# A change to a kernel

A Trainium2 kernel in raw Bass. Each change is traced through the code before it is run; then its result is given, and at the end why.

## The inputs

From the reference program:

~~~python
kernel_name = 'mk_adj_preln_d4_adj_r2_5a9217'
~~~

The reference program's inputs, by name, type and shape:

~~~text
x: float32 [2048, 128]
adj: float32 [2048, 2048]
L0_gnn_weight: float32 [128, 128]
L0_gnn_att_weight: float32 [4, 64]
L2_gnn_W: float32 [3, 128, 128]
L3_gnn_W: float32 [128, 128]
L3_gnn_a: float32 [1, 256]
~~~

## The kernel

This version passes the check below. Parts that the changes do not touch are left out, as marked.

~~~python
import math
import concourse.bass as bass
from concourse import mybir
from contextlib import ExitStack
F32 = mybir.dt.float32
F32R = mybir.dt.float32r
I32 = mybir.dt.int32
BF16 = mybir.dt.bfloat16
ALU = mybir.AluOpType
ACT = mybir.ActivationFunctionType
AX_X = mybir.AxisListType.X
P = 128
N = 2048
T = N // P
D = 128
# ... lines 16 to 26 left out
CHUNKS = ((0, 5), (5, 10), (10, 16))
NC = len(CHUNKS)
# ... lines 29 to 34 left out
def gnn_stack(nc, x, adj, w0, att0, w2, w3, a3, out):
    ctx = ExitStack()
    with ctx:
        def at(name, kb, shape, dt=F32):
            return nc.alloc_sbuf_tensor_at(name, shape, dt, offset=int((kb + LOW) * KB))
        def sem(name):
            return ctx.enter_context(nc.semaphore(name))
# ... lines 42 to 71 left out
        zc = [at(f"zc_{b}", B + 8 + 6 * b, [P, NC, H, P]) for b in range(4)]
        wc = [at(f"wc_{b}", B + 32 + 1.75 * b, [P, NC, WC]) for b in range(4)]
        ATc = [at(f"ATc_{b}", B + 39 + 0.75 * b, [P, NC, P], BF16) for b in range(2)]
# ... lines 75 to 110 left out
        Un = at("Un", 144, [P, T, D])
# ... lines 112 to 114 left out
        denc = [at(f"denc_{b}", 24 * b, [P, NC, N]) for b in range(2)]
# ... lines 116 to 125 left out
        um3 = at("um3", 203.375, [P, T])
        rp = at("rp", 203.5, [P, T, 2, 3], BF16)
        last3 = at("last3", 203.6875, [P, NC, 2])
        rest2 = at("rest2", 203.75, [P, T, 2])
        ATc3 = [at(f"ATc3_{b}", 196 + 1.5 * b, [P, NC, P]) for b in range(2)]
# ... lines 131 to 147 left out
        rc = [const(f"rc_{b}", [P, NC, 2]) for b in range(2)]
        mk = const("mk", [P, T])
        over3 = const("over3", [P, 1])
        dense3 = const("dense3", [P, 1], I32)
# ... lines 152 to 180 left out
        bank = [ctx.enter_context(nc.psum_tensor(f"bank{i}", [P, BANK], F32)) for i in range(8)]
# ... lines 182 to 205 left out
        pieces0_ready = sem("pieces0_ready")
        edge_bank = sem("edge_bank")
        some_ready = sem("some_ready")
        rank_bank = sem("rank_bank")
        iota_ready = sem("iota_ready")
        over_ready = sem("over_ready")
        over_bank = sem("over_bank")
        choice = sem("choice")
        g_ready = sem("g_ready")
        gathered = sem("gathered")
        w_copied = sem("w_copied")
        e_copied = sem("e_copied")
        exp0_ready = sem("exp0_ready")
        rows_ready = sem("rows_ready")
        rows_bank = sem("rows_bank")
        pc_ready = sem("pc_ready")
        pc_used = sem("pc_used")
        oc_copied = sem("oc_copied")
        rp_ready = sem("rp_ready")
        g3_ready = sem("g3_ready")
# ... lines 226 to 231 stand in the diff
        exp3_ready = sem("exp3_ready")
        qt_ready = sem("qt_ready")
        w3_ready = sem("w3_ready")
        ln_ready = sem("ln_ready")
        y_ready = sem("y_ready")
        t_ready = sem("t_ready")
        own3_ready = sem("own3_ready")
        yd_ready = sem("yd_ready")
        att3_ready = sem("att3_ready")
        att3_used = sem("att3_used")
        un3_kept = sem("un3_kept")
        ext_ready = sem("ext_ready")
        ext_bank = sem("ext_bank")
        guard_ready = sem("guard_ready")
        cur_ready = sem("cur_ready")
        uv_ready = sem("uv_ready")
        uv_free = sem("uv_free")
        p_ready = sem("p_ready")
        p_free = sem("p_free")
        oT_ready = sem("oT_ready")
# ... lines 252 to 260 left out
        acc_used = sem("acc_used")
        atr_ready = sem("atr_ready")
        xw_cur = sem("xw_cur")
        z_ready = sem("z_ready")
        den_ready = sem("den_ready")
        lo_ready = sem("lo_ready")
        num_bank = sem("num_bank")
        num_free = sem("num_free")
        dT_ready = sem("dT_ready")
        rec_ready = sem("rec_ready")
        att_ready = sem("att_ready")
        att_free = sem("att_free")
        u_bank = sem("u_bank")
        uT_ready = sem("uT_ready")
        u_turned = sem("u_turned")
        un_ready = sem("un_ready")
        pmax = sem("pmax")
        rec_seq = sem("rec_seq")
        act_seq = sem("act_seq")
        leaky_ready = sem("leaky_ready")
        dmax = sem("dmax")
        x_final = sem("x_final")
        passed = sem("passed")
# ... lines 284 to 290 stand in the diff
        def choose(engine, layer, by_slots, over_all):
            first = layer == 0
            engine.wait_ge(choice, 2 if first else 3)
            flag = engine.alloc_register(f"dense_{layer}_" + str(engine.engine).split(".")[-1])
            engine.reg_load(flag, (dense if first else dense3)[0:1, 0:1])
            with engine.If_ne(flag, 0):
                over_all()
            with engine.Else():
                by_slots()
        def sweep(engine, tile_step):
            for it in range(2):
                tile_step(it, it)
            with engine.Fori(1, HT - 1) as g:
                for b in range(2):
                    tile_step(2 * g + b, b)
            for it in range(T - 2, T):
                tile_step(it, it % 2)
        def within(it, ahead):
            return not isinstance(it, int) or 0 <= it + ahead < T
        def rounds(engine, lead, follow):
            lead(0, 0)
# ... lines 312 to 321 left out
        def steps(engine, lead, follow, turn=None):
# ... lines 323 to 338 left out
        def _(sp):
            sp.dma_start(X[:, :, :], x.rearrange("(t p) f -> p t f", p=P)).then_inc(x_loaded, 16)
            def load(it, b):
                sp.dma_start(a32[b][:, :], adj[bass.ds(it * P, P), :]).then_inc(a_loaded[b], 16)
# ... lines 343 to 355 left out
        def _(pool):
# ... lines 357 to 373 left out
            def diagonal(dst, col, n):
                if not isinstance(n, int) or n >= 2:
                    pool.wait_ge(bc_bank, n - 1)
                if not isinstance(n, int):
                    apart(pool)
                nc.gpsimd.tensor_tensor(dst[:, :].rearrange("p (t q) -> p t q", q=P),
                                        ident[:, :].unsqueeze(1).to_broadcast([P, 4, P]),
                                        col.unsqueeze(2).to_broadcast([P, 4, P]), ALU.mult).then_inc(diag_ready, 1)
# ... lines 382 to 387 left out
            for q in range(4):
                ts = slice(4 * q, 4 * q + 4)
                nc.gpsimd.tensor_tensor(rest0[:, :, 0:H * F1].rearrange("p t (h f) -> p t h f", f=F1), WH[:, ts, :, :],
                                        vcol[:, ts, :].unsqueeze(3).to_broadcast([P, 4, H, F1]),
                                        ALU.mult).then_inc(pieces0_ready, 1)
# ... lines 393 to 407 left out
            def over_all():
# ... lines 409 to 412 left out
                with pool.Fori(0, 2) as g:
                    for e in range(2):
                        h = 2 * g + e
                        pool.wait_ge(oT_ready, 4 * g + 2 * e + 2)
                        nc.gpsimd.tensor_copy(whc[e][:, :, :], WH[:, :, bass.ds(h, 1), :].rearrange("p t o f -> p t (o f)")).then_inc(cur_ready, 1)
                        nc.gpsimd.tensor_copy(cc[e][:, :], c1col[:, bass.ds(h, 1), :].rearrange("p o t -> p (o t)")).then_inc(cur_ready, 1)
                        nc.gpsimd.tensor_copy(cc2[e][:, :], c2col[:, bass.ds(h, 1), :].rearrange("p o t -> p (o t)")).then_inc(cur_ready, 1)
                        for half in range(2):
                            for k in range(4):
                                col = (pmcol, p2col)[k // 2]
                                t0 = HT * half + 4 * (k % 2)
                                diagonal(diag[k % 2], col[:, bass.ds(h, 1), t0:t0 + 4].rearrange("p o t -> p (o t)"),
                                         16 + 16 * g + 8 * e + 4 * half + k)
                pool.wait_ge(bc_bank, 48)
            def row_diagonals(it, b):
                pool.wait_ge(rows_bank, it + 1)
                if not isinstance(it, int):
                    apart(pool)
                nc.gpsimd.tensor_tensor(rows[b % 2][:, :, :], ident[:, :].unsqueeze(1).to_broadcast([P, H, P]),
                                        qcol[:, bass.ds(it, 1), :].rearrange("p o h -> p (o h)").unsqueeze(2)
                                        .to_broadcast([P, H, P]), ALU.mult).then_inc(rows_ready, 1)
# ... lines 434 to 464 left out
            def over_all3():
# ... lines 466 to 474 left out
                def z_step(jt, s=None):
                    for q in range(2):
                        if s is not None:
                            pool.wait_ge(lo_ready, 2 * s + q + 1)
                            if not isinstance(s, int):
                                apart(pool)
                        nc.gpsimd.tensor_tensor(zb[q][:, :, :],
                                                cB3[:, bass.ds(jt * P, P)].unsqueeze(1).to_broadcast([P, HT, P]),
                                                r3[:, HT * q:HT * q + HT].unsqueeze(2).to_broadcast([P, HT, P]),
                                                ALU.add).then_inc(z_ready, 1)
                def lo_step(s, jt, b):
# ... lines 486 to 490 left out
                    if isinstance(jt, int) and jt == T - 1:
# ... lines 492 to 495 left out
                def att_step(s, jt, b, half):
                    for c in range(2):
                        pool.wait_ge(rec_ready, 2 * s + c + 1)
                        nc.gpsimd.tensor_tensor(mx[c][:, :], dT[c][:, :], mx[c][:, :], ALU.mult).then_inc(att_ready, 1)
# ... lines 500 to 502 left out
            def times_own(it, b, c):
# ... lines 504 to 506 left out
                nc.gpsimd.tensor_tensor(own, own, yc[b][c][:, :], ALU.mult).then_inc(yd_ready, 1)
# ... lines 508 to 512 left out
            def by_slots3():
                sweep(pool, tile3)
                pool.wait_ge(num3_bank, 4 * (T - 1) + 8)
# ... lines 516 to 519 left out
        def _(act):
# ... lines 521 to 527 left out
            def turn_h(dst, use):
                for q in range(4):
                    act.wait_ge(hT_banks, 4 * use + q + 1)
                    nc.scalar.copy(dst[:, q * BANK:(q + 1) * BANK], bank[q][:, :]).then_inc(hT_ready, 1)
            def convert(g, b):
                act.wait_ge(a_loaded[b], 16 * g + 16)
                nc.scalar.copy(A[:, bass.ds(2 * g + b, 1), :].rearrange("p o n -> p (o n)"), a32[b][:, :]).then_inc(a_ready, 1)
# ... lines 535 to 541 left out
            nc.scalar.activation(qcol[:, :, :], qcol[:, :, :], ACT.Exp, scale=-0.8).then_inc(exp0_ready, 1)
            nc.scalar.activation(vcol[:, :, :], WX[:, :, H * F1:WC], ACT.Exp, scale=0.2).then_inc(exp0_ready, 1)
            act.wait_ge(exp0_ready, 2)
            nc.scalar.activation(WX[:, :, H * F1:WC], WX[:, :, H * F1:WC], ACT.Exp, scale=0.8).then_inc(exp0_ready, 1)
# ... lines 546 to 548 left out
            def over_all():
                for n in range(16):
                    act.wait_ge(bc_bank, n + 1)
                    nc.scalar.copy(cB[n // 4][:, (n % 4) * BANK:(n % 4 + 1) * BANK], bank[4 + n % 2][:, :]).then_inc(bc_copied, 1)
                with act.Fori(0, 2) as g:
                    for e in range(2):
                        for half in range(2):
                            u = 4 * g + 2 * e + half
                            for k in range(4):
# ... lines 558 to 560 left out
                                nc.scalar.copy((pmB, p2B)[k // 2][:, lo:lo + BANK], bank[4 + k % 2][:, :]).then_inc(bc_copied, 1)
# ... lines 562 to 570 left out
                            nc.scalar.copy(oT[half][:, 0:BANK], bank[2 * half][0:F1, :])
                            nc.scalar.copy(oT[half][:, BANK:HALF], bank[2 * half + 1][0:F1, :]).then_inc(oT_ready, 1)
            def slot_copies(it, b):
                act.wait_ge(gathered, it + 3)
                act.wait_ge(pc_used, it + 1)
                nc.scalar.copy(wc[b][:, :, :].rearrange("p c w -> p (c w)"), bank[b % 2][:, 0:NC * WC]).then_inc(w_copied, 1)
                act.wait_ge(pc_ready, it + 3)
                nc.scalar.copy(ATc[b % 2][:, :, :].rearrange("p c i -> p (c i)"),
                               bank[2 + b % 2][:, 0:NC * P]).then_inc(e_copied, 1)
            def copy_output(it):
                act.wait_ge(pc_used, it + 5)
                if not isinstance(it, int):
                    apart(act)
                nc.scalar.copy(Oc[:, bass.ds(it, 1), :, :].rearrange("p o h f -> p (o h f)"),
                               bank[7][:, 0:H * F1]).then_inc(oc_copied, 1)
            def previous_output(it, b):
                if not isinstance(it, int) or it > 0:
# ... lines 588 to 593 left out
            def products(dst, number, columns, turned=None, projected=None):
                for q in range(NG):
                    act.wait_ge(acc_used, NG * number + q + 1)
                    with act.Fori(0, GT // 2) as g:
                        for b in range(2):
                            act.wait_ge(mm_bank, T * number + GT * q + 2 * g + b + 1)
                            nc.scalar.copy(dst[q % 2][:, bass.ds(2 * g + b, 1), 0:columns].rearrange("p o n -> p (o n)"),
# ... lines 601 to 609 left out
            def odd_tile(t, done):
                act.wait_ge(mm_bank, done)
                nc.scalar.copy(Ar[t % 4][:, :, :], AT[:, :, t * P:t * P + P]).then_inc(ar_odd, 1)
            def wide_products(dst, number, turned=None, projected=None):
                for t in (1, 3):
                    odd_tile(t, T * number + (0 if number != 2 else t - 3))
                for q in range(NG):
                    act.wait_ge(acc_used, NG * number + q + 1)
                    for k in range(GT):
                        t = GT * q + k
                        act.wait_ge(mm_bank, T * number + t + 1)
                        nc.scalar.copy(dst[q % 2][:, k, 0:2 * D], bank[t % 2][:, 0:2 * D]).then_inc(mm_copied, 1)
# ... lines 622 to 631 left out
            def turned_group(dst, use):
                def run(q):
# ... lines 634 to 636 left out
                    nc.scalar.copy(dst[q % 2][:, :], bank[2 + q % 2][:, :]).then_inc(hT_ready, 1)
                return run
            def projected2(q):
                for t in range(GT * q, GT * q + GT):
                    act.wait_ge(proj_banks, 4 + t + 1)
                    nc.scalar.copy(ys[:, t, :], bank[4 + t % 4][:, 0:3 * D]).then_inc(proj_ready, 1)
            def projected3(q):
                act.wait_ge(proj_banks, 4 + T + 2 * q + 1)
                nc.scalar.copy(XW[:, GT * q:GT * q + 3, :].rearrange("p t f -> p (t f)"), bank[4][:, 0:3 * (D + 2)])
                nc.scalar.copy(XW[:, GT * q + 3, :], bank[7][:, 0:D + 2]).then_inc(proj_ready, 1)
                act.wait_ge(proj_ready, 4 + T + q + 1)
                ts = slice(GT * q, GT * q + GT)
                nc.scalar.activation(q3[:, ts].unsqueeze(2), XW[:, ts, D:D + 1], ACT.Exp, scale=0.99).then_inc(q3_ready, 1)
                act.wait_ge(proj_banks, 4 + T + 2 * q + 2)
                js = slice(q * BANK, q * BANK + BANK)
                nc.scalar.activation(qB3[:, js], bank[5][:, :], ACT.Exp, scale=0.99).then_inc(qt_ready, 1)
            for q in range(NG):
                act.wait_ge(shift_ready, q + 1)
                for t in range(GT * q, GT * q + GT):
                    last = nc.scalar.activation(h1[:, t, :], X[:, t, :], ACT.Relu, scale=rstd[:, t:t + 1],
# ... lines 657 to 662 left out
            for q in range(NG):
                act.wait_ge(bc_bank, 48 + q + 1)
                nc.scalar.copy(tB3[:, q * BANK:q * BANK + BANK], bank[6 - 4 * (q % 2)][:, :]).then_inc(bc_copied, 1)
            def broadcast_copies(n0):
                act.wait_ge(bc_copied, n0)
                for k in range(8):
                    act.wait_ge(bc_bank, n0 + k + 1)
                    nc.scalar.copy((cB3, rB3)[k // 4][:, (k % 4) * BANK:(k % 4 + 1) * BANK], bank[4 + k % 2][:, :]).then_inc(bc_copied, 1)
                act.wait_ge(bc_copied, n0 + 8)
            def over_all3():
                broadcast_copies(52)
                def den_step(s, jt, b):
                    act.wait_ge(num_bank, 2 * s + 2)
                    for q in range(2):
# ... lines 677 to 680 left out
                        nc.scalar.copy(den_hi[b][:, HT * q:HT * q + HT, :], z).then_inc(den_ready, 1)
                def dT_step(s, jt, b, half):
                    for c in range(2):
                        act.wait_ge(att_ready, 2 * s + c + 1)
                        apart(act)
                        lo = HALF * half + BANK * c
                        nc.scalar.activation(dT[c][:, :], rB3[:, lo:lo + BANK], ACT.Exp, bias=c3[:, bass.ds(jt, 1)])
                        nc.scalar.activation(dv[c][:, :], rB3[:, lo:lo + BANK], ACT.Exp, bias=c3s[:, bass.ds(jt, 1)],
                                             scale=0.01).then_inc(dT_ready, 1)
                    act.wait_ge(att_free, s + 1)
                    nc.scalar.copy(xwc[b][:, :], XW[:, bass.ds(jt, 1), 0:D].rearrange("p o f -> p (o f)")).then_inc(xw_cur, 1)
                steps(act, den_step, dT_step)
                for q in range(4):
                    act.wait_ge(u_bank, q + 1)
                    nc.scalar.copy(uT[:, q * BANK:(q + 1) * BANK], bank[4 + q][:, :]).then_inc(uT_ready, 1)
                for q in range(4):
                    act.wait_ge(u_turned, q + 1)
                    nc.scalar.copy(Un[:, 4 * q:4 * q + 4, :].rearrange("p t f -> p (t f)"), bank[q][:, :]).then_inc(un_ready, 1)
            def inverse(it, b, c):
                n = 4 * it + c
                act.wait_ge(num3_bank, n + 9)
                act.wait_ge(att3_used, n + 1)
# ... lines 703 to 713 stand in the diff
        @block.tensor
        def _(pe):
            def turn_h(src, layer, use):
                for t in range(T):
                    pe.wait_ge(h_ready, NG * layer + t // GT + 1)
                    last = nc.tensor.transpose(bank[t // 4][:, P * (t % 4):P * (t % 4) + P], src[:, t, :], ident[:, :])
                    if t % 4 == 3:
                        last.then_inc(hT_banks, 1)
            def broadcast(dg, n, b):
                pe.wait_ge(diag_ready, n + 1)
                if not isinstance(n, int) or n >= 2:
                    pe.wait_ge(bc_copied, n - 1)
                nc.tensor.matmul(bank[4 + b][:, :], ones[:, :], dg[b][:, :], start=True, stop=True).then_inc(bc_bank, 1)
            pe.wait_ge(const_ready, 7)
            turn_h(h0, 0, 0)
            pe.wait_ge(w_loaded, 80)
            for k in range(3):
                last = nc.tensor.transpose(bank[6][:, P * k:P * k + P], W2[:, k, :], ident[:, :])
            last.then_inc(w2T_banks, 1)
            pe.wait_ge(w2_ready, 1)
# ... lines 734 to 750 left out
            with pe.Fori(0, HT) as g:
                for b in range(2):
                    it = 2 * g + b
                    pe.wait_ge(a_ready, it + 1)
                    for grp in range(2):
                        pe.wait_ge(at_copied, 2 * it + grp + 1)
                        for k in range(8):
                            jt = 8 * grp + k
                            last = nc.tensor.transpose(
                                bankb[2 * b + grp][:, P * k:P * k + P],
                                A[:, bass.ds(it, 1), P * jt:P * jt + P].rearrange("p o n -> p (o n)"), identb[:, :])
                        last.then_inc(at_bank, 1)
                    pe.wait_ge(some_ready, it + 1)
                    for jt in range(T):
                        last = nc.tensor.matmul(bank[6 + b][:, jt:jt + 1],
                                                A[:, bass.ds(it, 1), P * jt:P * jt + P].rearrange("p o n -> p (o n)"),
# ... lines 767 to 775 left out
            for first, end in CHUNKS:
                for jt in range(first, end - 1):
                    nc.tensor.matmul(ranks[:, :, jt + 1:end], onesb[:, :],
                                     some[:, :, jt:jt + 1].to_broadcast([P, T, end - 1 - jt]), start=False, stop=False)
            nc.tensor.matmul(bank[4][:, 0:T * T], zeros[:, :], someF, start=False, stop=True).then_inc(rank_bank, 1)
            pe.wait_ge(over_ready, 1)
            nc.tensor.matmul(bank[5][:, 0:1], ones[:, :], over[:, :], start=True, stop=True).then_inc(over_bank, 1)
# ... lines 783 to 807 left out
            def gather(it, b):
# ... lines 809 to 811 left out
                for c, (first, end) in enumerate(CHUNKS):
                    for jt in range(first, end):
# ... lines 814 to 816 left out
                        last = nc.tensor.matmul(bank[2 + b % 2][:, P * c:P * c + P], G[b % 2][:, jt, :],
                                                AT[:, jt, bass.ds(it * P, P)], start=jt == first, stop=jt == end - 1)
# ... lines 819 to 824 left out
            def prepare(it, b):
                if not isinstance(it, int) or it < T - 1:
                    broadcast_rows(it + 1, (b + 1) % 4)
                    gather(it + 1, (b + 1) % 4)
            def slot_output(it, b):
                pe.wait_ge(pc_ready, it + 5)
                pe.wait_ge(w_copied, it + 3)
                if not isinstance(it, int) or it > 0:
                    pe.wait_ge(oc_copied, it)
                for h in range(H):
                    for c in range(NC):
                        last = nc.tensor.matmul(bank[7][:, F1 * h:F1 * h + F1], zc[b][:, c, h, :],
                                                wc[b][:, c, F1 * h:F1 * h + F1], start=c == 0, stop=c == NC - 1)
# ... lines 838 to 845 left out
            def product(adjacency, pieces, number, columns, turn=None, project=None):
                pe.wait_ge(pieces_ready, NG * number + NG)
                for q in range(NG):
                    with pe.Fori(0, GT // 2) as g:
                        for b in range(2):
                            pe.wait_ge(mm_copied, T * number + GT * q + 2 * g + b + 1)
                            for kt in range(T):
                                last = nc.tensor.matmul(bank[b][:, 0:columns],
                                                        adjacency[:, kt, bass.ds((GT * q + 2 * g + b) * P, P)],
# ... lines 855 to 916 left out
            nc.tensor.matmul(bank[7][:, 0:1], ones[:, :], over3[:, :], start=True, stop=True).then_inc(over_bank, 1)
# ... lines 918 to 925 left out
            def over_all3():
# ... lines 927 to 929 left out
                for c in range(4):
                    last = nc.tensor.matmul(bank[4 + c][:, :], zeros[:, :], zeros[:, 0:1].to_broadcast([P, BANK]),
                                            start=True, stop=False)
                def num_step(s, jt, b):
                    pe.wait_ge(lo_ready, 2 * s + 2)
                    pe.wait_ge(num_free, 2 * s + 2)
                    for kt in range(T):
                        if isinstance(s, int) and s % T == 0:
# ... lines 938 to 943 left out
                                if kt == T - 1 and part == 1:
                                    last.then_inc(num_bank, 1)
                def u_step(s, jt, b, half):
                    pe.wait_ge(xw_cur, s + 1)
                    for c in range(2):
                        pe.wait_ge(att_ready, 2 * s + c + 3)
                        last = nc.tensor.matmul(bank[4 + 2 * half + c][:, :], xwc[b][:, :], mx[c][:, :], start=False,
                                                stop=False)
                    last.then_inc(att_free, 1)
                steps(pe, num_step, u_step)
                for c in range(4):
                    nc.tensor.matmul(bank[4 + c][:, :], zeros[:, :], zeros[:, 0:1].to_broadcast([P, BANK]),
                                     start=False, stop=True).then_inc(u_bank, 1)
                pe.wait_ge(num_free, 4 * T + 4)
                for t in range(T):
                    pe.wait_ge(uT_ready, t // 4 + 1)
                    last = nc.tensor.transpose(bank[t // 4][:, P * (t % 4):P * (t % 4) + P], uT[:, P * t:P * t + P],
                                               ident[:, :])
                    if t % 4 == 3:
                        last.then_inc(u_turned, 1)
# ... lines 964 to 969 stand in the diff
                                         AT[:, jt, bass.ds(it * P, P)], start=jt == first, stop=jt == end - 1 and c > 0)
                    if c == 0:
                        nc.tensor.matmul(bank[4 + b][:, 0:P], Eb[:, bass.ds(it, 1), :].rearrange("p o s -> p (o s)"),
                                         identb[:, :], start=False, stop=True)
                    for jt in range(first, end):
                        last = nc.tensor.matmul(bank[4 + b][:, P * NC + 6 * c:P * NC + 6 * c + 6], G3[b][:, jt, :],
                                                rp[:, jt, :, :].rearrange("p w k -> p (w k)"),
                                                start=jt == first, stop=jt == end - 1)
# ... lines 978 to 983 stand in the diff
                    for part in range(NC):
                        last = nc.tensor.matmul(bank[c][:, P * k:P * k + P], denc[b][:, part, j0:j0 + P],
                                                ATc3[b][:, part, :], start=part == 0, stop=part == NC - 1)
                last.then_inc(num3_bank, 1)
            def u3(it, b, c):
                pe.wait_ge(att3_ready, 4 * it + c + 9)
                if c == 0:
                    pe.wait_ge(un3_kept, it + 1)
                for k in range(4):
                    last = nc.tensor.matmul(bank[6 + b][:, 0:D], yc[b][c][:, P * k:P * k + P], XW[:, 4 * c + k, 0:D],
                                            start=c == 0 and k == 0, stop=c == 3 and k == 3)
                last.then_inc(att3_used, 1)
            def tile3(it, b):
                for c in range(4):
                    num3(it, b, c)
                    if within(it, -1):
                        u3(it - 1, 1 - b, c)
                if within(it, 2):
                    gather3(it + 2, b)
            def by_slots3():
                pe.wait_ge(rp_ready, 10)
# ... lines 1005 to 1012 left out
        def _(dve):
# ... lines 1014 to 1039 left out
            def normal(layer, q, dst):
                dve.wait_ge(rstd_ready, NG * layer + q + 1)
                for t in range(GT * q, GT * q + GT):
                    last = nc.vector.tensor_scalar(dst[:, t, :], X[:, t, :], mv[:, t, 0:1], rstd[:, t:t + 1],
                                                   ALU.subtract, ALU.mult)
# ... lines 1045 to 1059 left out
            def join_wide(src, q, dst):
                then(nc.vector.tensor_tensor(dst[:, :, :], src[q % 2][:, :, D:2 * D], src[q % 2][:, :, 0:D], ALU.add))
                dve.sem_inc(acc_used, 1)
            def normal_group(layer, use, q, ring):
# ... lines 1064 to 1066 left out
                for k in range(GT):
                    t = GT * q + k
                    last = nc.vector.tensor_scalar(h[:, k, :], X[:, t, :], mv[:, t, 0:1], rstd[:, t:t + 1],
                                                   ALU.subtract, ALU.mult)
# ... lines 1071 to 1073 left out
            def join(src, number, q, dst):
# ... lines 1075 to 1077 left out
                dve.sem_inc(acc_used, 1)
# ... lines 1079 to 1087 left out
            for k in range(2):
                then(nc.vector.tensor_tensor(a3B[:, k, :], a3B[:, k, :], W3[:, 0:D], ALU.mult))
                then(nc.vector.tensor_reduce(W3[:, D + k:D + k + 1], a3B[:, k, :], AX_X, ALU.add))
            nc.vector.tensor_copy(a3B[:, :, :], W3[:, D:D + 2].unsqueeze(2).to_broadcast([P, 2, D])).then_inc(w3_ready, 1)
# ... lines 1092 to 1097 left out
            for k, col in enumerate((pcol, ccol)):
                then(nc.vector.tensor_tensor(pr, WH[:, :, :, 0:F],
                                             attB[:, :, F * k:F * k + F].unsqueeze(1).to_broadcast([P, T, H, F]), ALU.mult))
# ... lines 1101 to 1107 left out
            nc.vector.tensor_scalar(ext[:, H:2 * H], ext[:, H:2 * H], -1.0, None, ALU.mult).then_inc(ext_ready, 1)
            dve.wait_ge(ext_bank, 1)
            then(nc.vector.tensor_reduce(exm[:, :], bank[5][0:2 * H, 0:P], AX_X, ALU.max))
            nc.vector.tensor_scalar(exd[:, :], ident[0:2 * H, 0:2 * H], exm[:, 0:1], None, ALU.mult).then_inc(ext_ready, 1)
            dve.wait_ge(ext_bank, 2)
            then(nc.vector.tensor_copy(ctop[:, :], bank[5][:, 0:H]))
            then(nc.vector.tensor_scalar(cmin[:, :], bank[5][:, H:2 * H], -1.0, None, ALU.mult))
            then(nc.vector.tensor_tensor(spread[:, 0:H], ctop[:, :], cmin[:, :], ALU.subtract))
            then(nc.vector.tensor_reduce(spread[:, H:H + 1], spread[:, 0:H], AX_X, ALU.max))
            then(nc.vector.tensor_scalar(spread[:, H:H + 1], spread[:, H:H + 1], 60.0, None, ALU.is_gt))
            def leaky_sum(c):
                then(nc.vector.tensor_tensor(cmax[:, :, :], pcol[:, :, :], c, ALU.add))
                then(nc.vector.tensor_scalar(tcol[:, :, :], cmax[:, :, :], 0.2, None, ALU.mult))
                then(nc.vector.tensor_tensor(mcol[:, :, :], cmax[:, :, :], tcol[:, :, :], ALU.max))
            Cs = ctop[:, :].unsqueeze(1).to_broadcast([P, T, H])
# ... lines 1123 to 1126 left out
            for it in range(T):
# ... lines 1128 to 1133 left out
                nc.vector.tensor_scalar(some[:, it, :], bank[6 + it % 2][:, 0:T], 0.0, None,
                                        ALU.is_gt).then_inc(some_ready, 1)
# ... lines 1136 to 1139 left out
            then(nc.vector.tensor_tensor(slots[:, :, :], bank[4][:, 0:T * T].rearrange("p (i j) -> p i j", j=T),
                                         some[:, :, :], ALU.mult))
            then(nc.vector.tensor_reduce(over[:, :], slots[:, :, :].rearrange("p i j -> p (i j)"), AX_X, ALU.max))
            then(nc.vector.tensor_scalar(over[:, :], over[:, :], float(P - 1), None, ALU.is_gt))
            then(nc.vector.tensor_tensor(over[:, :], over[:, :], spread[:, H:H + 1], ALU.max))
            dve.sem_inc(over_ready, 1)
            nc.vector.tensor_copy(slotb[:, :, :], slots[:, :, :]).then_inc(choice, 1)
            dve.wait_ge(over_bank, 1)
            nc.vector.tensor_scalar(dense[:, :], bank[5][:, 0:1], 0.0, None, ALU.is_gt).then_inc(choice, 1)
            def finish(o):
# ... lines 1150 to 1153 left out
                then(nc.vector.tensor_tensor(Os[:, :, :, :], tcol[:, :, :].unsqueeze(3).to_broadcast([P, T, H, F1]),
                                             wsum[:, :, :].unsqueeze(1).to_broadcast([P, T, H, F1]), ALU.mult))
                then(nc.vector.tensor_tensor(Ow, Ow, Osw, ALU.add))
                then(nc.vector.reciprocal(tcol[:, :, :].unsqueeze(3), o[:, :, :, F:F1]))
                then(nc.vector.tensor_tensor(o[:, :, :, 0:F], o[:, :, :, 0:F],
                                             tcol[:, :, :].unsqueeze(3).to_broadcast([P, T, H, F]), ALU.mult))
                X4 = X[:, :, :].rearrange("p t (h f) -> p t h f", h=H)
                then(nc.vector.tensor_tensor(X4, X4, o[:, :, :, 0:F], ALU.add))
            def over_all():
# ... lines 1163 to 1167 left out
                for it in range(T):
                    for h in range(H):
                        then(nc.vector.tensor_tensor_reduce(out=junk[:, :], in0=A[:, it, :], in1=cB[h][:, :], scale=1.0,
                                                            scalar=0.0, op0=ALU.mult, op1=ALU.max,
                                                            accum_out=cmax[:, it, h:h + 1]))
                then(nc.vector.tensor_tensor(cmax[:, :, :], cmax[:, :, :],
                                             cmin[:, :].unsqueeze(1).to_broadcast([P, T, H]), ALU.add))
                leaky_sum(cmax[:, :, :])
                dve.wait_ge(pieces0_ready, 25)
                nc.vector.tensor_scalar(p2col[:, :, :].rearrange("p h t -> p t h"), pcol[:, :, :], 0.2, None,
                                        ALU.mult).then_inc(guard_ready, 1)
                nc.vector.tensor_tensor(pmcol[:, :, :].rearrange("p h t -> p t h"), pcol[:, :, :], mcol[:, :, :],
                                        ALU.subtract).then_inc(guard_ready, 1)
                nc.vector.tensor_scalar(c2col[:, :, :], c1col[:, :, :], 0.2, None, ALU.mult).then_inc(guard_ready, 1)
# ... lines 1182 to 1186 left out
                with dve.Fori(0, 2) as g:
                    for e in range(2):
                        for half in range(2):
# ... lines 1190 to 1202 left out
                            nc.vector.tensor_copy(O[:, HT * half:HT * half + HT, bass.ds(2 * g + e, 1), :].rearrange("p t o f -> p t (o f)"),
# ... lines 1204 to 1207 left out
            def one_hot(it, b):
                dve.wait_ge(gathered, it + 1)
                if not isinstance(it, int):
                    apart(dve)
                nc.vector.tensor_tensor(G[b % 2][:, :, :], iota[:, :].unsqueeze(1).to_broadcast([P, T, P]),
                                        slotb[:, bass.ds(it, 1), :].rearrange("p o j -> p (o j)").unsqueeze(2)
                                        .to_broadcast([P, T, P]), ALU.is_equal).then_inc(g_ready, 1)
            def next_one_hot(it, b):
                if not isinstance(it, int) or it < T - 1:
                    one_hot(it + 1, (b + 1) % 4)
            def slot_weights(it, b):
# ... lines 1219 to 1222 left out
                for c in range(NC):
                    for h in range(H):
                        last = nc.vector.scalar_tensor_tensor(
                            zc[b][:, c, h, :], bank[4 + 2 * (b % 2)][:, P * h:P * h + P],
                            wc[b][:, c, H * F1 + h:H * F1 + h + 1], ATc[b % 2][:, c, :], ALU.max, ALU.mult)
# ... lines 1228 to 1237 left out
            for q in range(NG):
                dve.wait_ge(rstd_ready, NG + q + 1)
                nc.vector.scalar_tensor_tensor(var[:, group(q)].unsqueeze(2), mv[:, group(q), 0:1], -1.0,
                                               rstd[:, group(q)].unsqueeze(2), ALU.mult, ALU.mult).then_inc(shift_ready, 1)
# ... lines 1242 to 1245 left out
            def layer1(q):
# ... lines 1247 to 1253 left out
                then(nc.vector.tensor_tensor(inv[:, gq], inv[:, gq], deg[:, gq], ALU.mult))
                join(accs, 0, q, sg)
                then(nc.vector.tensor_tensor(sg[:, :, :], sg[:, :, :], inv[:, gq].unsqueeze(2).to_broadcast([P, GT, D]),
                                             ALU.mult))
# ... lines 1258 to 1269 left out
            for q in range(NG):
                dve.wait_ge(mm_copied, T + GT * q + GT + 2)
                join_wide(accs, q, sg)
                then(nc.vector.scalar_tensor_tensor(sg[:, :, :], sg[:, :, :], 2.0, ys[:, group(q), D:2 * D], ALU.mult,
# ... lines 1274 to 1282 left out
            def one_hot3(it, b):
                dve.wait_ge(g3_used, it + 1)
                if not isinstance(it, int):
                    apart(dve)
                nc.vector.tensor_tensor(G3[b][:, :, :], iota[:, :].unsqueeze(1).to_broadcast([P, T, P]),
                                        slotb[:, bass.ds(it, 1), :].rearrange("p o j -> p (o j)").unsqueeze(2)
                                        .to_broadcast([P, T, P]), ALU.is_equal).then_inc(g3_ready, 1)
            one_hot3(0, 0)
            one_hot3(1, 1)
            nc.vector.memset(Eb[:, :, :], 0.0).then_inc(rp_ready, 1)
            nc.vector.tensor_copy(last3[:, :, 0:1], zeros[:, 0:NC].unsqueeze(2)).then_inc(rp_ready, 1)
            nc.vector.tensor_copy(last3[:, :, 1:2], ident[:, P - 1:P].to_broadcast([P, NC]).unsqueeze(2)).then_inc(rp_ready, 1)
            dve.wait_ge(rp_ready, 3)
            nc.vector.tensor_scalar(Eb[:, :, P - 1:P], mk[:, :].unsqueeze(2), 1.0, None, ALU.add).then_inc(rp_ready, 1)
            def exponentials(q):
# ... lines 1298 to 1300 left out
                for k, f in enumerate((1.0, 0.01, -0.99)):
                    last = nc.vector.tensor_scalar(x3[:, ts, k:k + 1], XW[:, ts, D + 1:D + 2], f * part, None, ALU.mult)
                then(last)
                then(nc.vector.tensor_scalar(e3[:, ts, :], x3[:, ts, :], 1.0 / math.factorial(TAYLOR), None, ALU.mult))
                for n in range(TAYLOR - 1, 0, -1):
                    then(nc.vector.scalar_tensor_tensor(e3[:, ts, :], e3[:, ts, :], 1.0 / math.factorial(n), x3[:, ts, :],
                                                        ALU.add, ALU.mult))
                then(nc.vector.tensor_scalar(e3[:, ts, :], e3[:, ts, :], 1.0, None, ALU.add))
                for _ in range(HALVINGS):
                    then(nc.vector.tensor_tensor(e3[:, ts, :], e3[:, ts, :], e3[:, ts, :], ALU.mult))
                dve.sem_inc(exp3_ready, 1)
            layer2(0)
            layer2(1)
            exponentials(0)
            layer2(2)
            exponentials(1)
            layer2(3)
            exponentials(2)
            dve.wait_ge(proj_ready, 4 + T + NG)
            then(nc.vector.tensor_tensor(cr2[:, :, :], CR, CR, ALU.mult))
            then(nc.vector.tensor_reduce(over3[:, :], cr2[:, :, :].rearrange("p t k -> p (t k)"), AX_X, ALU.max))
            nc.vector.tensor_scalar(over3[:, :], over3[:, :], 100.0, over[:, 0:1], ALU.is_gt, ALU.max).then_inc(over_ready, 1)
            for col, k in ((c3, 0), (r3, 1)):
# ... lines 1324 to 1329 stand in the diff
            nc.vector.tensor_tensor(rest2[:, :, :], ul3[:, :, :], rp[:, :, :, 0], ALU.subtract).then_inc(rp_ready, 1)
            dve.wait_ge(rp_ready, 7)
            nc.vector.tensor_copy(rp[:, :, :, 1], rest2[:, :, :]).then_inc(rp_ready, 1)
            dve.wait_ge(rp_ready, 8)
# ... lines 1334 to 1341 stand in the diff
                        nc.vector.tensor_copy(ATr[:, kt, :], AT[:, kt, HALF * half:HALF * half + HALF]).then_inc(atr_ready, 1)
                narrow(0, range(T))
                def leaky_step(s, jt, b):
                    for q in range(2):
                        dve.wait_ge(z_ready, 2 * s + q + 1)
                        nc.vector.scalar_tensor_tensor(zb[q][:, :, :], zb[q][:, :, :], 0.01, zb[q][:, :, :], ALU.mult,
                                                       ALU.max).then_inc(leaky_ready, 1)
                def rec_step(s, jt, b, half):
                    dve.wait_ge(att_free, s + 2)
                    for c in range(2):
                        dve.wait_ge(num_bank, 2 * s + c + 5)
                        nc.vector.tensor_scalar(mx[c][:, :], bank[2 * b + c][:, :], TINY, None, ALU.max).then_inc(rec_seq, 1)
                        dve.wait_ge(dT_ready, 2 * s + c + 1)
                        nc.vector.tensor_tensor(dT[c][:, :], dT[c][:, :], dv[c][:, :], ALU.max).then_inc(dmax, 1)
                        dve.wait_ge(dmax, 2 * s + c + 1)
                        nc.vector.scalar_tensor_tensor(dT[c][:, :], bank[2 * b + c][:, :], 0.0, dT[c][:, :],
                                                       ALU.not_equal, ALU.mult).then_inc(num_free, 1)
                        dve.wait_ge(rec_seq, 2 * s + c + 1)
                        dve.wait_ge(num_free, 2 * s + c + 5)
                        nc.vector.reciprocal(mx[c][:, :], mx[c][:, :]).then_inc(rec_ready, 1)
                def second_half():
                    dve.wait_ge(num_bank, 2 * T + 4)
                    narrow(1, range(T))
                steps(dve, leaky_step, rec_step, second_half)
                dve.wait_ge(un_ready, 4)
                for q in range(NG - 1):
# ... lines 1368 to 1375 stand in the diff
                    dve.wait_ge(denc_ready, 3 * it - 3)
                nc.vector.tensor_tensor(ul, last3[:, :, :].unsqueeze(3), pieces[:, :, :, 2:3], ALU.add).then_inc(rc_seq, 1)
                dve.wait_ge(rc_seq, 3 * it + 1)
                nc.vector.tensor_tensor(ul, ul, pieces[:, :, :, 1:2], ALU.add).then_inc(rc_seq, 1)
                dve.wait_ge(rc_seq, 3 * it + 2)
                nc.vector.tensor_tensor(ul, ul, pieces[:, :, :, 0:1], ALU.add).then_inc(rc_seq, 1)
                dve.wait_ge(rc_seq, 3 * it + 3)
                dve.sem_inc(e3_copied, 1)
            def den3(it, b, c):
                dve.wait_ge(rc_seq, 3 * it + 3)
                dve.wait_ge(num3_bank, 4 * it + 4)
                nc.vector.tensor_scalar(denc[b][:, c, :], qB3[:, :], rc[b][:, c, 0:1], rc[b][:, c, 1:2],
                                        ALU.mult, ALU.max).then_inc(denc_ready, 1)
            def own3(it, b):
                if within(it, -2):
                    dve.wait_ge(att3_ready, 4 * it + 4)
                if not isinstance(it, int):
                    apart(dve)
                nc.vector.tensor_tensor(dTc[b][:, :, :],
                                        tB3[:, bass.ds(it * P, P)].unsqueeze(1).to_broadcast([P, T, P]),
                                        q3[:, :].unsqueeze(2).to_broadcast([P, T, P]), ALU.max).then_inc(own3_ready, 1)
            def times_y(it, b, c):
                n = 4 * it + c
                dve.wait_ge(y_ready, n + 1)
                dve.wait_ge(att3_ready, n + 7)
                nc.vector.tensor_tensor(tc[c % 2][:, :], bank[c][:, :], yc[b][c][:, :], ALU.mult).then_inc(t_ready, 1)
            def refine(it, b, c):
                n = 4 * it + c
                dve.wait_ge(yd_ready, n + 1)
                dve.wait_ge(t_ready, n + 5)
# ... lines 1406 to 1417 stand in the diff
                for c in range(4):
                    if within(it, 1):
                        if c < NC:
                            den3(it + 1, 1 - b, c)
                        else:
                            own3(it + 1, 1 - b)
                    times_y(it, b, c)
                    if c > 0:
                        refine(it, b, c - 1)
                    if c == 2 and within(it, 2):
                        edges3(it + 2, b)
                    if not within(it, 1) and c < NG - 1:
                        if c == 0:
# ... lines 1431 to 1438 stand in the diff
                dve.wait_ge(q3_ready, NG)
                dve.wait_ge(qt_ready, NG)
                for c in range(NC):
                    den3(0, 0, c)
                dve.wait_ge(bc_copied, 52)
# ... lines 1444 to 1450 stand in the diff
            for q in range(NG):
                dve.wait_ge(mm_copied, 3 * T + GT * q + GT + 2)
                join_wide(accs3, q, s3)
                nc.vector.tensor_tensor(X[:, group(q), :], X[:, group(q), :], s3[:, :, :], ALU.add).then_inc(x_final, 1)
                dve.wait_ge(x_final, q + 1)
_INS = ["x", "adj", "L0_gnn_weight", "L0_gnn_att_weight", "L2_gnn_W", "L3_gnn_W", "L3_gnn_a"]
def kernel(**inputs):
    import numpy as np
    import concourse.bacc as bacc
    from concourse import mybir as mb
    from concourse.bass_utils import run_bass_kernel_spmd
    nc = bacc.Bacc("TRN2", target_bir_lowering=False, num_devices=1, dynamic_dma_scratch_size=1024)
    arrays, args = {}, []
    for name in _INS:
        a = np.ascontiguousarray(inputs[name])
        arrays[f"in_{name}"] = a
        args.append(nc.dram_tensor(f"in_{name}", a.shape, mb.dt.from_np(a.dtype), kind="ExternalInput").ap())
    args.append(nc.dram_tensor("out_0", (N, D), mb.dt.float32, kind="ExternalOutput").ap())
    gnn_stack(nc, *args)
    r = run_bass_kernel_spmd(nc, [arrays], core_ids=[0])
    return r.results[0]["out_0"]
~~~

## The check

Each version is built for the chip and then run in the instruction-level simulator with its race detector on. The run must end, and the outputs must be finite and agree with the reference within bounds. A version can fail by a data race, a semaphore race, a deadlock, NaN or inf, wrong values, a read of memory that it has not written, or a refusal by the build. The simulator fills memory that was never written with NaN and refuses most reads of bytes that still belong to an earlier tile.

## Change 1, to the kernel above

~~~diff
--- before.py
+++ after.py
@@ -226,6 +226,7 @@
         g3_used = sem("g3_used")
         rc_seq = sem("rc_seq")
         e3_copied = sem("e3_copied")
+        at3_ready = sem("at3_ready")
         denc_ready = sem("denc_ready")
         num3_bank = sem("num3_bank")
         q3_ready = sem("q3_ready")
@@ -284,7 +285,7 @@
         stored = sem("stored")
         CREDIT = {uv_free: 2, p_free: 2, oT_ready: 4, o_turned: 2, o_kept: 2, at_copied: 4, mm_copied: 2,
                   some_ready: 2, gathered: 2, w_copied: 2, e_copied: 2, rows_bank: 2, pc_ready: 4,
-                  g3_used: 2, e3_copied: 2, num3_bank: 8, acc_used: 2, t_ready: 4, att3_ready: 8, att3_used: 8, un3_kept: 2,
+                  g3_used: 2, e3_copied: 2, at3_ready: 2, num3_bank: 8, acc_used: 2, t_ready: 4, att3_ready: 8, att3_used: 8, un3_kept: 2,
                   pc_used: 4, num_bank: 4, num_free: 4, att_ready: 2, att_free: 2}
         def apart(engine):
             engine.sem_inc(passed, 1)
@@ -703,11 +704,29 @@
                 nc.scalar.activation(yc[b][c][:, :], bank[c][:, :], ACT.Ln).then_inc(ln_ready, 1)
                 act.wait_ge(ln_ready, n + 1)
                 nc.scalar.activation(yc[b][c][:, :], yc[b][c][:, :], ACT.Exp, scale=-1.0).then_inc(y_ready, 1)
+            def edges3(it, b):
+                act.wait_ge(g3_used, it + 3)
+                act.wait_ge(num3_bank, 4 * it + 4)
+                nc.scalar.copy(ATc3[b][:, :, :].rearrange("p c i -> p (c i)"), bank[4 + b][:, 0:NC * P]).then_inc(at3_ready, 1)
+            def keep3(it, b):
+                act.wait_ge(att3_used, 4 * it + 12)
+                if not isinstance(it, int):
+                    apart(act)
+                nc.scalar.activation(Un[:, bass.ds(it, 1), :].rearrange("p o f -> p (o f)"), bank[6 + b][:, 0:D], ACT.Copy,
+                                     scale=um3[:, bass.ds(it, 1)]).then_inc(un3_kept, 1)
             def tile3(it, b):
                 for c in range(4):
                     inverse(it, b, c)
+                if within(it, -1):
+                    keep3(it - 1, 1 - b)
+                if within(it, 2):
+                    edges3(it + 2, b)
             def by_slots3():
+                act.wait_ge(rp_ready, 10)
+                edges3(0, 0)
+                edges3(1, 1)
                 sweep(act, tile3)
+                keep3(T - 1, 1)
                 act.wait_ge(num3_bank, 4 * (T - 1) + 8)
             choose(act, 3, by_slots3, over_all3)
             wide_products(accs3, 3)
@@ -964,6 +983,7 @@
             def gather3(it, b):
                 pe.wait_ge(g3_ready, it + 1)
                 pe.wait_ge(e3_copied, it + 1)
+                pe.wait_ge(at3_ready, it + 1)
                 for c, (first, end) in enumerate(CHUNKS):
                     for jt in range(first, end):
                         nc.tensor.matmul(bank[4 + b][:, P * c:P * c + P], G3[b][:, jt, :],
@@ -978,6 +998,7 @@
                 last.then_inc(g3_used, 1)
             def num3(it, b, c):
                 pe.wait_ge(denc_ready, 3 * it + 3)
+                pe.wait_ge(at3_ready, it + 3)
                 pe.wait_ge(t_ready, 4 * it + c + 1)
                 for k in range(4):
                     j0 = P * (4 * c + k)
@@ -1324,6 +1345,8 @@
                 nc.vector.tensor_copy(col[:, :].unsqueeze(2), CR[:, :, k:k + 1])
             nc.vector.tensor_scalar(c3s[:, :].unsqueeze(2), CR[:, :, 0:1], 0.01, None, ALU.mult).then_inc(logits_ready, 1)
             exponentials(3)
+            dve.wait_ge(over_bank, 2)
+            nc.vector.tensor_scalar(dense3[:, :], bank[7][:, 0:1], 0.0, None, ALU.is_gt).then_inc(choice, 1)
             nc.vector.tensor_tensor(um3[:, :].unsqueeze(2), ul3[:, :, 0:1], mk[:, :].unsqueeze(2), ALU.mult).then_inc(rp_ready, 1)
             nc.vector.tensor_copy(rp[:, :, :, 0], ul3[:, :, :]).then_inc(rp_ready, 1)
             dve.wait_ge(rp_ready, 6)
@@ -1334,8 +1357,6 @@
             nc.vector.tensor_tensor(rest2[:, :, :], rest2[:, :, :], rp[:, :, :, 1], ALU.subtract).then_inc(rp_ready, 1)
             dve.wait_ge(rp_ready, 9)
             nc.vector.tensor_copy(rp[:, :, :, 2], rest2[:, :, :]).then_inc(rp_ready, 1)
-            dve.wait_ge(over_bank, 2)
-            nc.vector.tensor_scalar(dense3[:, :], bank[7][:, 0:1], 0.0, None, ALU.is_gt).then_inc(choice, 1)
             def over_all3():
                 def narrow(half, tiles):
                     for kt in tiles:
@@ -1368,8 +1389,6 @@
                     split_wide(Un[:, group(q), :], pcs3, q)
             def edges3(it, b):
                 dve.wait_ge(g3_used, it + 3)
-                dve.wait_ge(num3_bank, 4 * it + 4)
-                nc.vector.tensor_copy(ATc3[b][:, :, :].rearrange("p c i -> p (c i)"), bank[4 + b][:, 0:NC * P])
                 pieces = bank[4 + b][:, NC * P:NC * P + 6 * NC].rearrange("p (c w k) -> p c w k", w=2, k=3)
                 ul = rc[b][:, :, :].unsqueeze(3)
                 if within(it, -2):
@@ -1406,12 +1425,6 @@
                 nc.vector.scalar_tensor_tensor(yc[b][c][:, :], tc[c % 2][:, :], 2.0,
                                                dTc[b][:, 4 * c:4 * c + 4, :].rearrange("p j i -> p (j i)"),
                                                ALU.subtract, ALU.mult).then_inc(att3_ready, 1)
-            def keep3(it, b):
-                dve.wait_ge(att3_used, 4 * it + 12)
-                if not isinstance(it, int):
-                    apart(dve)
-                nc.vector.tensor_tensor(Un[:, bass.ds(it, 1), :].rearrange("p o f -> p (o f)"), bank[6 + b][:, 0:D],
-                                        um3[:, bass.ds(it, 1)].to_broadcast([P, D]), ALU.mult).then_inc(un3_kept, 1)
             def tile3(it, b):
                 if within(it, 2):
                     one_hot3(it + 2, b)
@@ -1431,8 +1444,6 @@
                             dve.wait_ge(un3_kept, GT * (NG - 1) + 2)
                         split_wide(Un[:, group(c), :], pcs3, c)
                 refine(it, b, 3)
-                if within(it, -1):
-                    keep3(it - 1, 1 - b)
             def by_slots3():
                 dve.wait_ge(rp_ready, 10)
                 edges3(0, 0)
@@ -1444,7 +1455,6 @@
                 own3(0, 0)
                 edges3(1, 1)
                 sweep(dve, tile3)
-                keep3(T - 1, 1)
                 dve.wait_ge(un3_kept, T + 2)
             choose(dve, 3, *counted(by_slots3, over_all3))
             split_wide(Un[:, group(NG - 1), :], pcs3, NG - 1)
~~~

### Trace

**Step 1. Inventory.**
- Hunk 1 declares semaphore `at3_ready`.
- Hunk 2 gives it a `CREDIT` of 2.
- Hunk 3 (act) adds `edges3` (`bank[4 + b][:, 0:384]` to `ATc3[b]`) and `keep3` (`bank[6 + b][:, 0:128]` times `um3` to `Un`), calls them from `tile3` and `by_slots3`, and adds a wait on `rp_ready` 10.
- Hunks 4 and 5 (pe) add `at3_ready` waits in `gather3` (it+1) and `num3` (it+3).
- Hunks 6 and 7 (dve) move the `dense3` computation, with its `over_bank` wait and `choice` increment, ahead of the `um3`/`rp` work.
- Hunk 8 (dve) drops the `num3_bank` wait and the `ATc3` copy from `edges3`.
- Hunks 9 to 11 drop `keep3` and its calls from dve.

**Step 2. `at3_ready` counts.** With credit 2, ACT `edges3(k)` brings the count to k+3. `gather3(0)` asks 1 and `gather3(1)` asks 2, both met by credit. `gather3(2)` asks 3, which is `edges3(0)`, the last reader of bank 4. A middle trip, `gather3(8)`, asks 9, which is `edges3(6)`, also bank 4. `gather3(15)` asks 16, which is `edges3(13)`, bank 5. `num3(0)` asks 3 (`edges3(0)`) and `num3(15)` asks 18 (`edges3(15)`). So the read of `ATc3[b]` follows its write, and the bank is reused only after the copy. The lines that place the credit are left out; the other credited names go through the same table.

**Step 3. Overwriting `ATc3[b]`.** ACT keeps `act.wait_ge(num3_bank, 4 * it + 4)`. The credit is 8, so `num3(k, 3)` gives 4k+12. For `edges3(2)` the value 12 is `num3(0,3)`, and for `edges3(15)` 64 is `num3(13,3)`. Each is the previous user of that buffer. `edges3(0)` and `edges3(1)` ask 4 and 8, which are credit. The earlier occupants of 196 to 199 KB are not printed; ACT starts only after `rp_ready` 10 and `g3_used` 3.

**Step 4. DVE `edges3` without the removed wait.** It now writes only `rc[b]`. Its readers are `den3`, on DVE, and `dve.wait_ge(denc_ready, 3 * it - 3)` covers them: for it=2 the value 3 is all of `den3(0)`. `denc` is still guarded by `num3_bank` 4*it+4 inside `den3`. `num3_bank` therefore protected only `ATc3` here. `e3_copied` still reports that DVE has read the pieces, and `gather3` waits for both readers.

**Step 5. Two readers of one bank.** ACT reads columns 0:384 of `bank[4 + b]` and DVE reads 384:402. Both are released by `g3_used` it+3, with no edge between them. For it=0 both have passed `rp_ready` 10 and wake on the same increment, so they overlap. Neither writes the bank, and PE is kept out by `e3_copied` and `at3_ready`, so no value depends on the order. The Trainium skill's page on PSUM, however, says two engines on one bank and quadrant at the same time collide even when both only read. On silicon this is a real hazard. Whether the simulator's detector reports a read beside a read is not shown by any printed line. This stays open as the main risk.

**Step 6. `keep3` on ACT.** PE's `u3(k, 3)` brings `att3_used` to 4k+12, exactly the wait. ACT `tile3(1, 1)` calls `keep3(0, 0)`, reading bank 6, which `u3(0)` wrote. `tile3(8, 0)` calls `keep3(7, 1)`, bank 7. After the sweep, `keep3(15, 1)` waits for 72 = 8 + 64. On reuse, `u3(it, 0)` asks `un3_kept` it+1, and `keep3(k)` gives k+3, so `u3(2)` waits for `keep3(0)`. `un3_kept` has only ACT as producer in the printed sweep.

**Step 7. Readers of `Un`.** At it=15, DVE waits `un3_kept` for 4*3+2 = 14, which is `keep3(11)`, before splitting groups 0 to 2 (tiles 0 to 11). Tiles written later are disjoint. Group 3 follows `dve.wait_ge(un3_kept, T + 2)` = 18, which is `keep3(15)`. Both waits survived the move, and they now do the cross-engine ordering.

**Step 8. `um3` and legality.** `um3` is written with the fifth `rp_ready` increment. The count is memset 1, two copies 2 and 3, `Eb` 4, `um3` 5, then 6 to 10. ACT's wait for 10 covers it. The operand is `[P, 1]` fp32 in SBUF, used as `scale`; the passing code gives ACT `scale=rstd[:, t:t + 1]` and a dynamic `bias=c3[:, bass.ds(jt, 1)]`. The ScalarE page allows a pointer scale, and Copy is in every table set. The outputs are fp32 SBUF, so values match the former copy and product. The bias is an implicit zero.

**Step 9. Does the new ACT order close a cycle?** ACT `tile3(it)` runs four inverses, then needs `u3(it-1, 3)`, then `gather3(it+2)`. PE `tile3(it)` needs `t_ready` from `times_y(it-1, c)` and `att3_ready` from `refine(it-1, c)`, both in DVE tile it-1. `gather3(it+2)` needs `one_hot3(it+2)` at the head of DVE tile it, DVE `edges3(it)` and ACT `edges3(it)` from tile it-2. None needs ACT's later work. DVE at c=2 waits for `gather3(it+2)`; before that PE needs only tile it-1 results. PE `u3(it, 0)` needs `keep3(it-2)`, issued in ACT tile it-1. At the start, `edges3(0)` and `edges3(1)` need gathers 0 and 1, which credit allows. The last `edges3` is for 15, issued at it=13. PE's closing `u3(15)` calls are in left-out lines. No cycle appears.

**Step 10. Earlier `choice`.** `dense3` needs `over_bank` 2, from the matmul into bank 7, which precedes PE's branch. PE needs no `rp_ready` before that matmul in the printed lines. After release, PE waits `rp_ready` 10, ACT now waits the same, and Pool's `times_own` works on DVE's `own3` output, though its own wait is in left-out lines. In `over_all3`, `c3`, `c3s` and `r3` are written before the moved lines. PE's zeroing of bank 7 follows the `choice` increment, hence DVE's read. Whether an early dense-branch write overlaps `ul3` or `rp` is decided by left-out addresses.

**Step 11. Weighing.** Counts, buffer reuse, `Un` readers and `um3` all close. The riskiest new access is ACT's read of `bank[4 + b]` beside DVE's read of the same bank. Against PE's next write it is closed by `pe.wait_ge(at3_ready, it + 1)`; between the two readers nothing orders it. If the detector counts paired reads, the run would fail as a bank conflict at `edges3(0)`. Judged as ordinary memory accesses, two reads are no race, so the forecast leans to a pass.

Verdict before the run: it passes the check (chance of passing: 69 in 100).

### Result

The version failed with a data race.

~~~text
PsumBankConflict: PSUM bank conflict (core 0): Activation READ(bank4) and the earlier DVE READ(bank4) both use PSUM bank 4, partitions 0-31, and nothing orders them: the earlier instruction is DVE instruction #689 and engine Activation is only synchronized with DVE instructions through #688.
Prior Instruction I-10877 : DVE TensorTensor wait:S[g3_used]>=3 out=[dt.float32@rc_0_189_set:[[6, 128], [1, 6]]] in=[dt.float32@last3_176_set:[[6, 128], [1, 6]], dt.float32@bank4_set+386:[[512, 128], [3, 6]]] op=AluOpType.add  update:S[rc_seq]++1
Current Instruction I-2385 : ACT TensorCopy wait:S[num3_bank]>=4 out=[dt.float32@ATc3_0_178_set:[[384, 128], [1, 384]]] in=[dt.float32@bank4_set:[[512, 128], [1, 384]]]  update:S[at3_ready]++1
~~~

## Trying a fix

Step 5 found this: ACT's `edges3(0)` copy, released at `num3_bank` 4, reads bank 4 beside DVE instruction #689, released at `g3_used` 3. With one reader on ACT and the other on DVE in one bank, a repair must order both readers. DVE's `e3_copied` follows its last read, so ACT should wait for `it + 3`.

~~~diff
--- before.py
+++ after.py
@@ -707,4 +707,5 @@
             def edges3(it, b):
                 act.wait_ge(g3_used, it + 3)
+                act.wait_ge(e3_copied, it + 3)
                 act.wait_ge(num3_bank, 4 * it + 4)
                 nc.scalar.copy(ATc3[b][:, :, :].rearrange("p c i -> p (c i)"), bank[4 + b][:, 0:NC * P]).then_inc(at3_ready, 1)
~~~

With credit 2, `e3_copied` reaches it+3 only after DVE's third read in `edges3(it)`, so ACT's copy follows all three; `at3_ready` already holds back the next gather. The new risk is a cycle. DVE reaches `edges3(it + 2)` after `times_y(it, 2)`, which of ACT needs only work issued earlier, and `edges3(1)` too needs of ACT only earlier work. Left-out addresses and the pointer scale in `keep3` remain as smaller risks. Chance of passing: 82 in 100.

The patched version passed the check.

The run confirms the order, but the version was not run on a chip. The patch cures the fault: DVE's third read of the pieces precedes `e3_copied`, hence ACT's copy. It gives up the overlap of the two reads and keeps the copy and `keep3` on ACT. The `g3_used` wait left above it is now implied, since DVE passes its own first. The moved `choice` and ACT `keep3` were not tested alone.

## Why change 1 failed

The rule that decides is in the message and on the Trainium skill's PSUM page: two engines may not use one bank and quadrant at once, reads against reads included, even at disjoint columns. There a chip raises `PSUM_COLLISION` (status 1004), and colliding readers mostly get wrong data. Before the change both reads stood on DVE, in one queue, so no pair of reading engines met.

The trace in hindsight. Step 5 found the exact pair and tile, and cited the page, but left it open because no printed line showed how the detector treats "a read beside a read". Step 11 then decided it by "Judged as ordinary memory accesses, two reads are no race". That assumption was unchecked: the check's list of outcomes names a data race but does not say how a PSUM bank conflict is counted, and the page includes read against read. Step 5's "no value depends on the order" holds for either order of the two reads, but on a chip it fails when they overlap. "They overlap" was too firm: they may overlap.

The printed counts in steps 2, 3, 6 and 7 recount correctly. Step 4 holds that the removed `num3_bank` wait protected only `ATc3`; the hazard comes from moving the copy, not from dropping that wait.

To carry over. When a change puts accesses to one PSUM bank and quadrant on two engines, reads included, look for completion waits that order them, directly or through another engine. Disjoint columns and a guard against the next matmul do not order them.
